# A change to a kernel

A Trainium2 kernel in raw Bass. Each change is traced through the code before it is run; then its result is given, and at the end why.

## The inputs

From the reference program:

~~~python
kernel_name = 'mk_adaln_attn_ffn_d1_seqx_r4_bd2cd5'
~~~

The reference program's inputs, by name, type and shape:

~~~text
x: float32 [16, 256, 256]
itok_B_0_8: int32 [16]
itok_B_0_15: int32 [16]
L0_cond_W1: float32 [10, 256, 64]
L0_cond_b1: float32 [10, 64]
L0_cond_W2: float32 [10, 64, 256]
L0_cond_b2: float32 [10, 256]
L0_cond_gamma: float32 [10, 256]
L0_cond_beta: float32 [10, 256]
L0_attn_segment_pos: int32 [2, 512]
L0_attn_Wq: float32 [256, 256]
L0_attn_Wk: float32 [16, 256]
L0_attn_Wv: float32 [16, 256]
L0_attn_Wf: float32 [256, 256]
L0_attn_bf: float32 [256]
L0_cond2_fc1_w: float32 [1024, 256]
L0_cond2_fc1_b: float32 [1024]
L0_cond2_fc2_w: float32 [192, 1024]
L0_cond2_fc2_b: float32 [192]
L0_cond2_experts_w: float32 [16, 64, 1024]
L0_cond2_experts_b: float32 [16, 64]
L0_ffn_w1_w: float32 [1024, 256]
L0_ffn_w1_s: float32 [1024]
L0_ffn_w2_w: float32 [1024, 256]
L0_ffn_w2_s: float32 [1024]
L0_ffn_h1_w: float32 [1024, 1024]
L0_ffn_h1_s: float32 [1024]
L0_ffn_h2_w: float32 [1024, 1024]
L0_ffn_h2_s: float32 [1024]
L0_ffn_w3_w: float32 [256, 1024]
L0_ffn_w3_s: float32 [256]
~~~

## The kernel

This version passes the check below. Parts that the changes do not touch are left out, as marked.

~~~python
from contextlib import ExitStack
import numpy as np
import concourse.bass as bass
from concourse import mybir
F32 = mybir.dt.float32
F32R = mybir.dt.float32r
BF16 = mybir.dt.bfloat16
I32 = mybir.dt.int32
U16 = mybir.dt.uint16
ALU = mybir.AluOpType
ACT = mybir.ActivationFunctionType
AX = mybir.AxisListType
P = 128
B, T, D = 16, 256, 256
KD = D // P
NT = T // P
TOK = B * T
L, A = 10, 64
NH, HD = 16, 16
NP = NH // 2
SLOT = 64
MAX_ROW = 3 * HD
SLOTS = 3
V_ROWS = ((MAX_ROW + 2, 14), (SLOT + MAX_ROW + 2, 2))
HID = 1024
KH = HID // P
E, PART = 16, 64
SHARED = D - PART
EPS = 1e-5
QSCALE = HD ** -0.5
HEAD = 1
HEAD_STARTED = "xa_split expert_split y_ready yc_split out_ready unit_mm act_ready y_stored x1_stored x1_out out_stored c12_ready low_step".split()
TW = 512
TILES = TOK // TW
BT = TW // T
# ... lines 36 to 38 left out
FFN_COLS = W3_AT + KH * D
HALF = HID // 2
KB = HALF // P
PAIRS = TOK // (2 * TW)
CHUNKS = 2 * KB
A11, A12, A22, S1, S2, S3, S4, A21 = range(8)
STORED = 7
FACTORS = (A11, A12, S2, S3, A22, S1, S4)
PRODUCTS = len(FACTORS)
P1, P2, P6, P7, P4, P5, P3 = range(PRODUCTS)
OPERANDS = 2 * PRODUCTS + 4
OP_RING = 3
W_LOADS = 2 * 2 * PRODUCTS
W_RING = 7
W_PIECES = 6
CHECKED = CHUNKS + W_PIECES
HOMES = (dict(b11=0, b12=1, b21=2, b22=3, t1=0, t2=4, t3=1, t4=2, c11=5, c21=4, c22=1, c12=2),
         dict(b11=5, b12=2, b21=4, b22=1, t1=5, t2=0, t3=2, t4=4, c11=3, c21=0, c22=2, c12=4))
def operand_home(o):
    if o < 2 * PRODUCTS:
        return HOMES[o // PRODUCTS][("b11", "b21", "t2", "t3", "t4", "t1", "b22")[o % PRODUCTS]]
    return HOMES[1][("c11", "c21", "c22", "c12")[o - 2 * PRODUCTS]]
LATE = (2, 5)
FILLS = 6
UNITS = 2 * FILLS
PIECE = FFN_COLS // W_PIECES
TWO_PAD = 1
WARM_LOADS, WARM_NORM = 9, 14
FIRST_BANKS = (4, 5, 6, 7, 4, 5, 0, 1)
def max_unit(u):
    return (0, 2 * u, 2) if u < 4 else (1, u - 4, 1)
def score_fill(f):
    if f in LATE:
        return 4 * LATE.index(f), 4, P, P
    return 2 * [0, 1, None, 2, 3][f], 2, 0, 0
def build(nc, x_t, x_tok, lang, expert, cond_w1, cond_w2, cond_vec, w_q, w_kv, w_f, b_f, ident_d, mask_d, key_row_d,
          fc1_w, fc1_b, fc2_w, fc2_b, exp_w, exp_b, ffn_d, hid_d, ffn_s, out_t):
    ctx = ExitStack()
    with ctx:
        def sb(name, shape, dt=F32, where=ctx):
            return where.enter_context(nc.sbuf_tensor(name, shape, dt))
        def sem(name):
            return ctx.enter_context(nc.semaphore(name))
        banks = [ctx.enter_context(nc.psum_tensor(f"bank{i}", [P, 512], F32)) for i in range(8)]
        ring, side, max_bank, score_bank = banks[0:2], banks[2:4], banks[4:6], banks[6:8]
        ffn_scratch = nc.dram_tensor("ffn_scratch", (P, FFN_COLS), F32).ap()
        hid_scratch = nc.dram_tensor("hid_scratch", (2, STORED, P, KB, HALF), F32).ap()
        x1_scratch = nc.dram_tensor("x1_scratch", (P, KD, TOK), F32).ap()
        y_scratch = nc.dram_tensor("y_scratch", (P, KD, TOK), F32).ap()
# ... lines 88 to 104 left out
        before_ring.close()
        w_ring = sb("w_ring", [P, W_RING, KB // 2, HALF], F32R)
        SC_W1, SC_W2, SC_H1, SC_H2 = (scales[:, i * KH:(i + 1) * KH] for i in range(4))
        SC_W3 = scales[:, 4 * KH:4 * KH + KD]
        s = {}
        for name in """
                warm_made sp_settled pool_settled dve_settled raw_loaded const_loaded ffn_copied ffn_loaded const_made ident_made row_made
                front_loaded hidden_mm hidden_out adapted_mm u_out norm_t_mm norm_t_out q_mm q_hi q_low q_moved kv_mm keys_hi keys_out kv_out v_t_mm values_out
                stats_ready moments_ready veps_ready rstd_ready norm_ready
                max_mm max_out m2_hi m2_ready max_t_mm max_t_out maxima_moved
                score_mm exp_done masked early_mm early_out late_mm late_out
                pv_t_mm recip_done att_out att_t_mm att_t_out proj_mm x1_out resid_loaded x1_stored
                phase2_over fc1_hi_made fc1_split fc2_loaded fc2_hi_made fc2_split
# ... lines 118 to 150 left out
        kv = sb("kv", [P, T], F32, one)
        q_t1 = sb("q_t1", [P, NP, T], F32R, one)
        keys1 = sb("keys1", [P, 2, T], F32R, one)
        key_row = sb("key_row", [P, 4], F32, one)
        ident_b = sb("ident_b", [P, P], BF16, one)
        mask = sb("mask", [P, 4, P], BF16, one)
# ... lines 157 to 163 left out
        q_t, keys = [q_t0, q_t1, q_t2], [keys0, keys1, keys2]
# ... lines 165 to 173 left out
        att_t = sb("att_t", [P, KD, T], F32, one)
        resid = sb("resid", [P, KD, T], F32, one)
        x1 = sb("x1", [P, KD, T], F32, one)
# ... lines 177 to 189 left out
        def g_hi(k):
            return g_parts[k // (KH // 2)][:, 0, k % (KH // 2), :]
        def g_lo(k):
            return g_parts[k // (KH // 2)][:, 1, k % (KH // 2), :]
# ... lines 194 to 200 left out
        u3 = sb("u3", [P, KB, TW], F32, three)
        sil = sb("sil", [P, 2, TW], F32, three)
        resid2 = sb("resid2", [P, 2, KD, TW], F32, three)
        outs = sb("outs", [P, KD, TW], F32, three)
        three.close()
        warm = att[:, :, :].bitcast(BF16)
        block = ctx.enter_context(nc.Block())
        def is_first(n):
            return isinstance(n, int) and n == 0
        def all_iterations(eng, iteration):
            iteration(-1, 2, True, True, False, False)
            iteration(0, 0, True, True, True, False)
            with eng.Fori(0, (B - 4) // SLOTS) as third:
                for step in (1, 2, 3):
                    iteration(SLOTS * third + step, step % SLOTS, True, True, True, True)
            iteration(B - 3, 1, True, True, True, True)
            iteration(B - 2, 2, False, True, True, True)
            iteration(B - 1, 0, False, False, True, True)
        def settle(eng, name):
            eng.sem_inc(s[name], 1)
        @block.sync
        def _(sp):
            def language(n):
                return sp.value_load(lang[0:1, bass.ds(n, 1)], min_val=0, max_val=L - 1)
            def load_inputs(n, l):
                sp.wait_ge(s["adapted_mm"], n)
                sp.dma_start(xt[:, :, :], x_t[:, :, bass.ds(n * T, T)]).then_inc(s["front_loaded"], 16)
                sp.dma_start(w1c[:, :, 0:A], cond_w1[bass.ds(l, 1)].rearrange("a p k h -> p (a k) h")).then_inc(s["front_loaded"], 16)
                sp.dma_start(w2c[:, :], cond_w2[bass.ds(l, 1)].rearrange("a p h -> p (a h)")).then_inc(s["front_loaded"], 16)
            def load_rest(n, l):
                sp.wait_ge(s["u_out"], n)
                sp.wait_ge(s["norm_t_out"], n)
                settle(sp, "sp_settled")
                sp.dma_start(xtok[:, :, :], x_tok[bass.ds(n, 1)].rearrange("a p t d -> p (a t) d")).then_inc(s["front_loaded"], 16)
                sp.dma_start(vec[:, :], cond_vec[bass.ds(l, 1)].rearrange("a p c -> p (a c)")).then_inc(s["front_loaded"], 16)
            def load_front(n):
                l = language(n)
                load_inputs(n, l)
                load_rest(n, l)
            def load_resid(b):
                if not is_first(b):
                    sp.wait_ge(s["x1_out"], HEAD + KD * b)
                sp.dma_start(resid[:, :, :], x_t[:, :, bass.ds(b * T, T)]).then_inc(s["resid_loaded"], 16)
            def move_queries(n, slot):
                sp.wait_ge(s["q_low"], n + 1)
                settle(sp, "sp_settled")
                for i, part in enumerate((q_high, q_rest, q_high)):
                    for par in range(2):
                        row = SLOT * par + HD * i
                        sp.dma_start(q_t[slot][row:row + HD, :, :].bitcast(F32), part[:, par, :].bitcast(F32)).then_inc(s["q_moved"], 16)
            def move_maxima(n, slot):
                sp.wait_ge(s["max_t_out"], n + 1)
                settle(sp, "sp_settled")
                for par in range(2):
                    for part in range(2):
                        row, at = SLOT * par + MAX_ROW + part, (2 * par + part) * NP
                        sp.dma_start(q_t[slot][row:row + 1, :, :].bitcast(F32), m_t[at:at + NP, :].bitcast(F32)).then_inc(s["maxima_moved"], 16)
            def store_x1(b):
                sp.wait_ge(s["x1_out"], HEAD + KD * (b + 1))
                sp.dma_start(x1_scratch[:, :, bass.ds(b * T, T)], x1[:, :, :]).then_inc(s["x1_stored"], 16)
            def store_ffn():
                sp.dma_start(ffn_scratch[:, :], ffn_d).then_inc(s["ffn_copied"], 16)
            def load_ffn():
                sp.wait_ge(s["ffn_copied"], 16)
                sp.dma_start(ffn_w[:, :].bitcast(F32), ffn_scratch[:, :]).then_inc(s["ffn_loaded"], 16)
            def expert_ids(t):
                return [sp.value_load(expert[0:1, t * BT + j:t * BT + j + 1], min_val=0, max_val=E - 1) for j in range(BT)]
            def load_expert(t, ids):
                if t:
                    sp.wait_ge(s["expert_split"], HEAD + BT * t)
                for j, e in enumerate(ids):
                    sp.dma_start(exp_raw[:, j], exp_w[bass.ds(e, 1)].rearrange("a p k h -> p (a k) h")).then_inc(s["expert_loaded"], 16)
            def load_expert_bias(t, ids):
                if t:
                    sp.wait_ge(s["y_ready"], HEAD + (1 + BT) * t)
                    settle(sp, "sp_settled")
                for j, e in enumerate(ids):
                    sp.dma_start(fc2_bias[SHARED - P:P, 1 + j:2 + j], exp_b[bass.ds(e, 1)].rearrange("a p o -> p (a o)")).then_inc(s["bias_loaded"], 16)
            def load_x(t):
                sp.wait_ge(s["xa_split"], HEAD + t)
                sp.dma_start(xa[:, :, :], x1_scratch[:, :, t * TW:(t + 1) * TW]).then_inc(s["xa_loaded"], 16)
            def store_y(t):
                sp.wait_ge(s["y_ready"], HEAD + (1 + BT) * (t + 1))
                sp.dma_start(y_scratch[:, :, t * TW:(t + 1) * TW], y[:, :, :]).then_inc(s["y_stored"], 16)
            def load_y(t):
                sp.wait_ge(s["yc_split"], HEAD + t)
                sp.dma_start(yc[:, :, :], y_scratch[:, :, t * TW:(t + 1) * TW]).then_inc(s["yc_loaded"], 16)
            def load_w(pair, j):
                if j >= W_RING:
                    sp.wait_ge(s["h_mm"], KB * (2 * PRODUCTS * pair + (j - W_RING) // 2 + 1))
                elif pair:
                    sp.wait_ge(s["h_mm"], KB * (2 * PRODUCTS * (pair - 1) + (j + W_LOADS - W_RING) // 2 + 1))
                layer, i = divmod(j // 2, PRODUCTS)
                k = KB // 2 * (j % 2)
                sp.dma_start(w_ring[:, j % W_RING].bitcast(F32), hid_scratch[layer, FACTORS[i], :, k:k + KB // 2, :]).then_inc(w_loaded[j % W_RING], 16)
            def load_resid2(pair):
                if pair:
                    sp.wait_ge(s["out_ready"], HEAD + 2 * KD * pair)
                for half in range(2):
                    at = (2 * pair + half) * TW
                    sp.dma_start(resid2[:, half], x1_scratch[:, :, at:at + TW]).then_inc(s["resid2_loaded"], 16)
            sp.dma_start(xt[:, :, :], x_t[:, :, 0:T]).then_inc(s["front_loaded"], 16)
            sp.dma_start(xtok[:, :, :], x_tok[0]).then_inc(s["front_loaded"], 16)
            sp.dma_start(ident[:, :], ident_d).then_inc(s["const_loaded"], 16)
            sp.dma_start(wq[:, :, :], w_q).then_inc(s["const_loaded"], 16)
            sp.dma_start(wkv[:, :, :], w_kv).then_inc(s["const_loaded"], 16)
            sp.dma_start(wf[:, :, :], w_f).then_inc(s["const_loaded"], 16)
            sp.dma_start(bf[:, :], b_f).then_inc(s["const_loaded"], 16)
            sp.dma_start(mask[:, :, :], mask_d).then_inc(s["const_loaded"], 16)
            sp.dma_start(key_row[:, :], key_row_d).then_inc(s["const_loaded"], 16)
            load_resid(0)
            for k in range(KD):
                sp.dma_start(fc1_raw[:, k, :], fc1_w[:, k]).then_inc(s["raw_loaded"], 16)
            sp.dma_start(fc1_bias[:, :], fc1_b).then_inc(s["raw_loaded"], 16)
            sp.dma_start(scales[:, :], ffn_s).then_inc(s["raw_loaded"], 16)
            load_front(1)
            sp.wait_ge(s["const_made"], 1)
            move_queries(0, 0)
            load_front(2)
            sp.wait_ge(s["const_made"], 3)
            move_queries(1, 1)
            move_maxima(0, 0)
            load_front(3)
            move_queries(2, 2)
            move_maxima(1, 1)
            for c in range(2):
# ... lines 327 to 399 left out
            sp.wait_ge(s["out_stored"], HEAD + 16 * TILES)
        @block.gpsimd
        def _(pool):
            for name in HEAD_STARTED:
                pool.sem_inc(s[name], HEAD)
            nc.gpsimd.memset(q_t[0][:, :, :].bitcast(F32), 0.0).then_inc(s["const_made"], 1)
            nc.gpsimd.memset(half[:, :], -0.5).then_inc(s["const_made"], 1)
            nc.gpsimd.memset(q_t[1][:, :, :].bitcast(F32), 0.0).then_inc(s["const_made"], 1)
            for slot in range(SLOTS):
                nc.gpsimd.memset(values[slot][:, :, :], 0.0).then_inc(s["const_made"], 1)
            pool.wait_ge(s["const_made"], 3 + SLOTS)
            for slot in range(SLOTS):
                nc.gpsimd.memset(values[slot][:, :, HD:HD + 1], 1.0).then_inc(s["const_made"], 1)
            nc.gpsimd.memset(q_t[2][:, :, :].bitcast(F32), 0.0).then_inc(s["const_made"], 1)
            nc.gpsimd.memset(ones[:, :], 1.0).then_inc(s["const_made"], 1)
            pool.wait_ge(s["const_loaded"], 112)
            nc.gpsimd.tensor_copy(ident_b[:, :], ident[:, :]).then_inc(s["ident_made"], 1)
            def rstd_of(n):
                pool.wait_ge(s["veps_ready"], n + 1)
                if is_first(n):
                    pool.wait_ge(s["const_made"], 2)
                nc.gpsimd.tensor_tensor(rstd[:, :], veps[:, :], half[:, :], ALU.pow).then_inc(s["rstd_ready"], 1)
            def causal(b, f):
                pool.wait_ge(s["exp_done"], UNITS * b + 2 * f + 2)
                settle(pool, "pool_settled")
                first = score_fill(f)[0]
                v = p1[:, first // 4] if f in LATE else p0[:, first // 2]
                v = v.rearrange("p a c t -> p (a c) t")[:, :, 0:P]
                nc.gpsimd.affine_select(out=v, in_=v, compare_op=ALU.is_ge, fill=0.0, base=0,
                                        pattern=[[0, v.shape[1]], [1, P]], channel_multiplier=-1).then_inc(s["masked"], 1)
# ... lines 430 to 458 left out
            def combine(c, i):
                if i:
                    pool.wait_ge(s["comb_made"], 4 * c + i)
                else:
                    pool.wait_ge(comb_loaded[c % 2], 32 * (c // 2 + 1))
                out, in0, in1, op = [(S1, A21, A22, ALU.add), (S2, S1, A11, ALU.subtract), (S3, A11, A21, ALU.subtract), (S4, A12, S2, ALU.subtract)][i]
                w = comb[c % 2]
                nc.gpsimd.tensor_tensor(w[:, out, :], w[:, in0, :], w[:, in1, :], op).then_inc(s["comb_made"], 1)
            rstd_of(0)
            all_iterations(pool, iteration)
            pool.wait_ge(s["score_mm"], UNITS * (B - 1))
            def cond2_tile(t):
                pool.wait_ge(s["expert_loaded"], 16 * BT * (t + 1))
                if t:
                    pool.wait_ge(s["unit_mm"], HEAD + (KH + KD) * t)
                settle(pool, "pool_settled")
                for j in range(BT):
                    nc.gpsimd.tensor_copy(fc2b_hi[:, :, j, SHARED - P:P], exp_raw[:, j]).then_inc(s["expert_hi"], 1)
                pool.wait_ge(s["expert_hi"], BT * (t + 1))
                for j in range(BT):
                    nc.gpsimd.tensor_tensor(fc2b_lo[:, :, j, SHARED - P:P], exp_raw[:, j], fc2b_hi[:, :, j, SHARED - P:P].bitcast(F32), ALU.subtract).then_inc(s["expert_split"], 1)
                if t + 2 < CHUNKS:
                    pool.wait_ge(s["act_ready"], HEAD + KH * (t + 1))
                    for i in range(4):
                        combine(t + 2, i)
            for t in range(TILES):
                cond2_tile(t)
            pool.wait_ge(s["expert_split"], HEAD + BT * TILES)
            pool.sem_inc(s["phase2_over"], 1)
        @block.scalar
        def _(act):
            def hidden(n):
                act.wait_ge(s["hidden_mm"], n + 1)
                nc.scalar.activation(h_t[0:A, :], side[0][0:A, 0:T], ACT.Relu, bias=vec[0:A, 4:5]).then_inc(s["hidden_out"], 1)
            def affine(n):
                act.wait_ge(s["norm_t_mm"], n + 1)
                for k in range(KD):
                    last = nc.scalar.activation(norm_t[:, k, :], side[0][:, k * T:(k + 1) * T], ACT.Identity,
                                                bias=vec[:, 2 + k:3 + k], scale=vec[:, k:k + 1])
                last.then_inc(s["norm_t_out"], 1)
            def queries_high(n):
                act.wait_ge(s["q_mm"], n + 1)
                if not is_first(n):
                    act.wait_ge(s["q_moved"], 96 * n)
                nc.scalar.activation(q_high[:, :, :], ring[0][:, :].rearrange("p (a t) -> p a t", a=2), ACT.Copy, scale=QSCALE).then_inc(s["q_hi"], 1)
            def keys_copied(n):
                act.wait_ge(s["kv_mm"], n + 1)
                if not is_first(n):
                    act.wait_ge(s["keys_out"], 2 * n)
                nc.scalar.activation(kv[:, :], ring[1][:, 0:T], ACT.Copy).then_inc(s["kv_out"], 1)
            def keys_high(n, slot):
                act.wait_ge(s["kv_out"], n + 1)
                for par in range(2):
                    nc.scalar.activation(keys[slot][:, par, :], kv[:, :], ACT.Identity,
                                         bias=key_row[:, 2 * par:2 * par + 1], scale=key_row[:, 2 * par + 1:2 * par + 2]).then_inc(s["keys_hi"], 1)
            def exponential(b, u):
                act.wait_ge(s["score_mm"], UNITS * b + u + 1)
                f, par = u // 2, u % 2
                first = score_fill(f)[0]
                dst = p1[:, first // 4, par] if f in LATE else p0[:, first // 2, par]
                nc.scalar.activation(dst.rearrange("p c t -> p (c t)"), score_bank[par][:, :], ACT.Exp).then_inc(s["exp_done"], 1)
            def products_out(b, late):
                act.wait_ge(s["late_mm" if late else "early_mm"], b + 1)
                g = 2 if late else 0
                nc.scalar.activation(pv[:, g:g + 2, :], ring[0 if late else 1][:, :].rearrange("p (g t) -> p g t", g=2),
                                     ACT.Copy).then_inc(s["late_out" if late else "early_out"], 1)
            def attention_out(b):
                act.wait_ge(s["att_t_mm"], b + 1)
                nc.scalar.activation(att_t[:, :, :], side[1][:, :].rearrange("p (k t) -> p k t", k=KD), ACT.Copy).then_inc(s["att_t_out"], 1)
            def maxima_out(n):
                act.wait_ge(s["max_t_mm"], n + 1)
                if not is_first(n):
                    act.wait_ge(s["maxima_moved"], 64 * n)
                nc.scalar.activation(m_t[:, :], max_bank[1][0:4 * NP, 0:T], ACT.Copy).then_inc(s["max_t_out"], 1)
            def iteration(b, slot, front, maxima, softmax, tail):
                if not softmax:
# ... lines 535 to 580 left out
            def low_halves(w):
                return w.bitcast(U16).rearrange("p (n h) -> p n h", h=2)[:, :, 0]
            def load_chunk(c):
                act.wait_ge(s["comb_stored"], 16 * (c - 1))
                act.wait_ge(s["comb_checked"], c - 1)
                act.dma_start(comb[c % 2][:, A11:A11 + 3, :], hid_d[c, :, 0:3, :]).then_inc(comb_loaded[c % 2], 16)
                act.dma_start(comb[c % 2][:, A21, :], hid_d[c, :, 3, :]).then_inc(comb_loaded[c % 2], 16)
            def store_chunk(c):
                act.wait_ge(s["comb_made"], 4 * (c + 1))
                layer, k = divmod(c, KB)
                if c:
                    act.wait_ge(s["comb_stored"], 16 * c)
                act.dma_start(hid_scratch[layer, :, :, k, :].rearrange("s p c -> p s c"), comb[c % 2][:, 0:STORED, :]).then_inc(s["comb_stored"], 16)
            def check_chunk(c):
                act.wait_ge(s["comb_made"], 4 * (c + 1))
                if c:
                    act.wait_ge(s["comb_checked"], c)
                if c > 1:
                    act.wait_ge(s["low_step"], HEAD + c - 1)
                nc.scalar.activation(junk[:, :], low_halves(comb[c % 2][:, 0:STORED, :].rearrange("p s c -> p (s c)")), ACT.Copy,
                                     accum_out=low_sums[:, c:c + 1]).then_inc(s["comb_checked"], 1)
            def check_piece(t):
                act.wait_ge(s["comb_checked"], t + 2)
                nc.scalar.activation(junk[:, 0:PIECE], low_halves(ffn_w[:, t * PIECE:(t + 1) * PIECE]), ACT.Copy,
                                     accum_out=low_sums[:, t + CHUNKS:t + CHUNKS + 1]).then_inc(s["low_step"], 1)
            l = act.value_load(lang[0:1, 0:1], min_val=0, max_val=L - 1)
            act.wait_ge(s["row_made"], 2)
            act.dma_start(w1c[:, :, 0:A], cond_w1[bass.ds(l, 1)].rearrange("a p k h -> p (a k) h")).then_inc(s["front_loaded"], 16)
            act.dma_start(w2c[:, :], cond_w2[bass.ds(l, 1)].rearrange("a p h -> p (a h)")).then_inc(s["front_loaded"], 16)
            act.dma_start(vec[:, :], cond_vec[bass.ds(l, 1)].rearrange("a p c -> p (a c)")).then_inc(s["front_loaded"], 16)
            act.wait_ge(s["warm_made"], 1)
            nc.scalar.activation(warm_row[0:1, :], warm[0:1, 1, 0:1], ACT.Relu)
            act.wait_ge(s["front_loaded"], 80)
            hidden(0)
            affine(0)
            act.wait_ge(s["const_loaded"], 112)
            queries_high(0)
            keys_copied(0)
            keys_high(0, 0)
            all_iterations(act, iteration)
            act.wait_ge(s["ffn_loaded"], 16)
            def cond2_tile(t):
                for m in range(KH):
# ... lines 624 to 636 left out
                    bank = banks[m % 6 if t else FIRST_BANKS[m]]
                    nc.scalar.activation(g_raw[:, m % 2, :], bank[:, :], ACT.Gelu, bias=fc1_bias[:, m:m + 1]).then_inc(s["raw_ready"], 1)
            for t in range(TILES):
                cond2_tile(t)
# ... lines 641 to 683 left out
            def y_high(t):
                act.wait_ge(s["yc_loaded"], 16 * (t + 1))
                act.wait_ge(s["in_mm"], 2 * KH * (t - 1))
                nc.scalar.activation(yc_hi[:, t % 2], yc[:, :, :], ACT.Copy).then_inc(s["yc_hi"], 1)
            def silu(pair, half, m):
                n = 2 * KH * pair + KH * half + m
                act.wait_ge(s["in_mm"], 2 * n + 1)
                if n >= 2:
                    act.wait_ge(s["prod_ready"], n - 1)
                nc.scalar.activation(sil[:, m % 2, :], banks[(2 * m) % 8][:, :], ACT.Silu, scale=SC_W1[:, m:m + 1]).then_inc(s["sil_ready"], 1)
            def hidden_layer(pair, layer):
                run, at, o = 2 * pair + layer, HOMES[layer], PRODUCTS * layer
                sc = (SC_H1, SC_H2)[layer]
                def first_product(m):
                    act.wait_ge(s["h_mm"], KB * (PRODUCTS * run + P1) + m + 1)
                    act.wait_ge(s["c12_ready"], HEAD + KB * run)
                    nc.scalar.activation(u2[:, m, :], banks[m][:, :], ACT.Copy).then_inc(s["p1_out"], 1)
                def gelu(block, row, m, src, made):
                    nc.scalar.activation(x_blk[:, at[block], m], src, ACT.Gelu, scale=sc[:, KB * row + m:KB * row + m + 1]).then_inc(s[made], 1)
                first_product(0)
                first_product(1)
# ... lines 705 to 751 left out
        def _(dve):
            def add_adapted(n):
                dve.wait_ge(s["adapted_mm"], n + 1)
                nc.vector.tensor_tensor(u[:, :, :], side[1][:, :].rearrange("p (t d) -> p t d", t=NT), xtok[:, :, :], ALU.add).then_inc(s["u_out"], 1)
                dve.wait_ge(s["u_out"], n + 1)
                for t in range(NT):
                    nc.vector.bn_stats(stats[:, t, :], u[:, t, :]).then_inc(s["stats_ready"], 1)
                dve.wait_ge(s["stats_ready"], NT * (n + 1))
                settle(dve, "dve_settled")
                for t in range(NT):
                    nc.vector.bn_aggr(moments[:, t, :], stats[:, t, :]).then_inc(s["moments_ready"], 1)
                dve.wait_ge(s["moments_ready"], NT * (n + 1))
                nc.vector.tensor_scalar(veps[:, :], moments[:, :, 1], EPS, None, ALU.add).then_inc(s["veps_ready"], 1)
            def normalise(n):
                dve.wait_ge(s["rstd_ready"], n + 1)
                for t in range(NT):
                    nc.vector.tensor_scalar(norm[:, t, :], u[:, t, :], moments[:, t, 0:1], rstd[:, t:t + 1],
                                            ALU.subtract, ALU.mult).then_inc(s["norm_ready"], 1)
            def keys_low(n, slot):
                dve.wait_ge(s["keys_hi"], 2 * (n + 1))
                for par, rows in enumerate((slice(32, 64), slice(96, 128))):
                    nc.vector.tensor_tensor(keys[slot][rows, par, :], kv[rows, :], keys[slot][rows, par, :].bitcast(F32),
                                            ALU.subtract).then_inc(s["keys_out"], 1)
            def queries_low(n):
                dve.wait_ge(s["q_hi"], n + 1)
                nc.vector.scalar_tensor_tensor(out=q_rest[:, :, :], in0=ring[0][:, :].rearrange("p (a t) -> p a t", a=2), scalar=QSCALE,
                                               in1=q_high[:, :, :].bitcast(F32), op0=ALU.mult, op1=ALU.subtract).then_inc(s["q_low"], 1)
            def values_of(n, slot):
                dve.wait_ge(s["v_t_mm"], n + 1)
                if n in (0, 1, 2) if isinstance(n, int) else False:
                    dve.wait_ge(s["const_made"], 3 + 2 * SLOTS)
                src, at = ring[1][:, T:2 * T].rearrange("p (t c) -> p t c", t=NT), 0
                for row, rows in V_ROWS:
                    nc.vector.tensor_copy(values[slot][:, :, at:at + rows], src[:, :, row:row + rows]).then_inc(s["values_out"], 1)
                    at += rows
            def maximum(n, u):
                dve.wait_ge(s["max_mm"], UNITS * n + u + 1)
                t, first, pairs = max_unit(u)
                nc.vector.tensor_reduce(neg_max[:, t, first:first + pairs, :].rearrange("p c a -> p (c a)"),
                                        max_bank[u % 2][:, :].rearrange("p (c k) -> p c k", c=2 * pairs),
                                        AX.X, ALU.max, negate=True).then_inc(s["max_out"], 1)
            def split_fc1(k):
                dve.wait_ge(s["raw_loaded"], 64)
                nc.vector.tensor_copy(fc1_hi[:, k, :], fc1_raw[:, k, :]).then_inc(s["fc1_hi_made"], 1)
                dve.wait_ge(s["fc1_hi_made"], k + 1)
                nc.vector.tensor_tensor(fc1_lo[:, k, :], fc1_raw[:, k, :], fc1_hi[:, k, :].bitcast(F32), ALU.subtract).then_inc(s["fc1_split"], 1)
            def split_maxima(b):
                dve.wait_ge(s["max_out"], UNITS * (b + 1))
                nm = neg_max[:, :, :, :].rearrange("p t c a -> p t a c")
                nc.vector.tensor_copy(m2[:, :, :, 0, :].bitcast(F32R), nm).then_inc(s["m2_hi"], 1)
                dve.wait_ge(s["m2_hi"], b + 1)
                nc.vector.tensor_tensor(m2[:, :, :, 1, :].bitcast(F32R), nm, m2[:, :, :, 0, :], ALU.subtract).then_inc(s["m2_ready"], 1)
            def attention(b, t):
                dve.wait_ge(s["pv_t_mm"], NT * b + t + 1)
                o = side[t][:, :].rearrange("p (h c) -> p h c", h=NH)
                nc.vector.reciprocal(recip[:, t, :], o[:, :, HD]).then_inc(s["recip_done"], 1)
                dve.wait_ge(s["recip_done"], NT * b + t + 1)
                nc.vector.tensor_tensor(att[:, t, :].rearrange("p (h c) -> p h c", h=NH), o[:, :, 0:HD],
                                        recip[:, t, :].rearrange("p (h c) -> p h c", c=1).broadcast_to([P, NH, HD]), ALU.mult).then_inc(s["att_out"], 1)
            def add_residual(b):
                dve.wait_ge(s["resid_loaded"], 16 * (b + 1))
                dve.wait_ge(s["x1_stored"], HEAD + 16 * b)
                dve.wait_ge(s["proj_mm"], b + 1)
                for m in range(KD):
                    nc.vector.scalar_tensor_tensor(out=x1[:, m, :], in0=side[0][:, m * T:(m + 1) * T], scalar=bf[:, m:m + 1], in1=resid[:, m, :],
                                                   op0=ALU.add, op1=ALU.add).then_inc(s["x1_out"], 1)
# ... lines 818 to 878 left out
            def split_fc2b():
                dve.wait_ge(s["fc2_loaded"], 16)
                dve.wait_ge(s["score_mm"], UNITS * (B - 1))
                for j in range(BT):
                    nc.vector.tensor_copy(fc2b_hi[:, :, j, 0:SHARED - P], fc2_raw[:, :, P:SHARED]).then_inc(s["fc2_hi_made"], 1)
                dve.wait_ge(s["fc2_hi_made"], BT)
                for j in range(BT):
                    nc.vector.tensor_tensor(fc2b_lo[:, :, j, 0:SHARED - P], fc2_raw[:, :, P:SHARED], fc2b_hi[:, :, j, 0:SHARED - P].bitcast(F32),
                                            ALU.subtract).then_inc(s["fc2_split"], 1)
            def split_fc2a():
                nc.vector.tensor_copy(fc2a_hi[:, :, :], fc2_raw[:, :, 0:P]).then_inc(s["fc2_hi_made"], 1)
                dve.wait_ge(s["fc2_hi_made"], 1 + BT)
                nc.vector.tensor_tensor(fc2a_lo[:, :, :], fc2_raw[:, :, 0:P], fc2a_hi[:, :, :].bitcast(F32), ALU.subtract).then_inc(s["fc2_split"], 1)
            def split_x(t):
                dve.wait_ge(s["xa_loaded"], 16 * (t + 1))
                if not is_first(t):
                    dve.wait_ge(s["unit_mm"], HEAD + (KH + KD) * (t - 1) + KH)
                nc.vector.tensor_copy(xa_hi[:, :, :], xa[:, :, :]).then_inc(s["xa_hi"], 1)
                dve.wait_ge(s["xa_hi"], t + 1)
                nc.vector.tensor_tensor(xa_lo[:, :, :], xa[:, :, :], xa_hi[:, :, :].bitcast(F32), ALU.subtract).then_inc(s["xa_split"], 1)
            nc.vector.memset(warm, 0.0).then_inc(s["warm_made"], 1)
            nc.vector.memset(w1c[:, :, :], 0.0).then_inc(s["row_made"], 1)
            nc.vector.memset(h_t[A:A + 1, :], 1.0).then_inc(s["row_made"], 1)
            dve.wait_ge(s["front_loaded"], 80)
            add_adapted(0)
            normalise(0)
            queries_low(0)
            keys_low(0, 0)
            values_of(0, 0)
            all_iterations(dve, iteration)
            def y_low(t):
                dve.wait_ge(s["yc_hi"], t + 1)
                nc.vector.tensor_tensor(yc_lo[:, t % 2], yc[:, :, :], yc_hi[:, t % 2].bitcast(F32), ALU.subtract).then_inc(s["yc_split"], 1)
            def split_first_y():
                dve.wait_ge(s["yc_loaded"], 16)
                dve.wait_ge(s["unit_mm"], HEAD + (KH + KD) * (TILES - 1) + KH)
                nc.vector.tensor_copy(yc_hi[:, 0], yc[:, :, :]).then_inc(s["yc_hi"], 1)
                y_low(0)
            def fold_low():
                dve.wait_ge(s["comb_checked"], CHUNKS)
                dve.wait_ge(s["low_step"], HEAD + W_PIECES)
                nc.vector.tensor_reduce(low_top[:, :], low_sums[:, :], AX.X, ALU.max).then_inc(s["low_step"], 1)
                dve.wait_ge(s["low_step"], HEAD + W_PIECES + 1)
                nc.vector.tensor_scalar(low_bits[:, :], low_top[:, :], 1.0, None, ALU.min).then_inc(s["bits_max"], 1)
            def cond2_tile(t, more):
                if not more:
# ... lines 925 to 944 left out
                dve.wait_ge(s["unit_mm"], HEAD + (KH + KD) * t + KH + 1)
                nc.vector.tensor_scalar(y[:, 0, :], banks[6][:, :], fc2_bias[:, 0:1], None, ALU.add).then_inc(s["y_ready"], 1)
                dve.wait_ge(s["unit_mm"], HEAD + (KH + KD) * t + KH + 2)
                for j in range(BT):
                    nc.vector.tensor_scalar(y[:, 1, j * T:(j + 1) * T], banks[7][:, j * T:(j + 1) * T], fc2_bias[:, 1 + j:2 + j], None, ALU.add).then_inc(s["y_ready"], 1)
            cond2_tile(0, True)
            with dve.Fori(1, TILES - 1) as t:
# ... lines 952 to 957 left out
            def low(pair, o, k):
                dve.wait_ge(s["op_hi"], KB * (OPERANDS * pair + o) + k + 1)
                nc.vector.tensor_tensor(op_lo[:, o % OP_RING, k], x_blk[:, operand_home(o), k], op_hi[:, o % OP_RING, k].bitcast(F32),
                                        ALU.subtract).then_inc(s["op_ready"], 1)
            def gated(pair, half, m):
                n = 2 * KH * pair + KH * half + m
                dve.wait_ge(s["sil_ready"], n + 1)
                dve.wait_ge(s["in_mm"], 2 * n + 2)
                block = HOMES[0][("b11", "b12", "b21", "b22")[2 * (m // KB) + half]]
                nc.vector.scalar_tensor_tensor(out=x_blk[:, block, m % KB], in0=banks[(2 * m + 1) % 8][:, :], scalar=SC_W2[:, m:m + 1],
                                               in1=sil[:, m % 2, :], op0=ALU.mult, op1=ALU.mult).then_inc(s["prod_ready"], 1)
            def hidden_layer(pair, layer):
                run, at, o = 2 * pair + layer, HOMES[layer], PRODUCTS * layer
                def product_done(i, m):
                    dve.wait_ge(s["h_mm"], KB * (PRODUCTS * run + i) + m + 1)
# ... lines 973 to 1043 left out
        def _(pe):
            mm = nc.tensor.matmul
            def adapter_in(n, tail):
                pe.wait_ge(s["front_loaded"], 80 * (n + 1))
                if not is_first(n):
                    pe.wait_ge(s["norm_t_out"], n)
                    if tail:
                        pe.wait_ge(s["x1_out"], HEAD + KD * (n - 3))
                for k in range(KD):
                    last = mm(side[0][:, 0:T], w1c[:, k, :], xt[:, k, :], start=k == 0, stop=k == KD - 1)
                last.then_inc(s["hidden_mm"], 1)
            def adapter_out(n, tail):
                pe.wait_ge(s["hidden_out"], n + 1)
                if not is_first(n):
                    pe.wait_ge(s["u_out"], n)
                    if tail:
                        pe.wait_ge(s["att_t_out"], n - 3)
                for t in range(NT):
                    last = mm(side[1][:, t * D:(t + 1) * D], h_t[:, t * P:(t + 1) * P], w2c[:, :], start=True, stop=True)
                last.then_inc(s["adapted_mm"], 1)
            def norm_transposed(n, tail):
                pe.wait_ge(s["norm_ready"], NT * (n + 1))
                if tail:
                    pe.wait_ge(s["att_out"], NT * (n - 3) + 1)
                for k in range(KD):
                    for t in range(NT):
                        last = nc.tensor.transpose(side[0][:, k * T + t * P:k * T + (t + 1) * P], norm[:, t, k * P:(k + 1) * P], ident[:, :])
                last.then_inc(s["norm_t_mm"], 1)
            def project_queries(n, tail):
                pe.wait_ge(s["norm_t_out"], n + 1)
                if tail:
                    pe.wait_ge(s["late_out"], n - 2)
                elif not is_first(n):
                    pe.wait_ge(s["q_low"], n)
                for m in range(KD):
                    for k in range(KD):
                        last = mm(ring[0][:, m * T:(m + 1) * T], wq[:, k, m * P:(m + 1) * P], norm_t[:, k, :], start=k == 0, stop=k == KD - 1)
                last.then_inc(s["q_mm"], 1)
            def project_keys(n, tail):
                if tail:
                    pe.wait_ge(s["early_out"], n - 2)
                elif not is_first(n):
                    pe.wait_ge(s["values_out"], 2 * n)
                for k in range(KD):
                    last = mm(ring[1][:, 0:T], wkv[:, k, :], norm_t[:, k, :], start=k == 0, stop=k == KD - 1)
                last.then_inc(s["kv_mm"], 1)
            def values_transposed(n):
                pe.wait_ge(s["kv_out"], n + 1)
                for t in range(NT):
                    last = nc.tensor.transpose(ring[1][:, T + t * P:T + (t + 1) * P], kv[:, t * P:(t + 1) * P], ident[:, :])
                last.then_inc(s["v_t_mm"], 1)
            def max_scores(n, slot, u):
                t, first, pairs = max_unit(u)
                dst = max_bank[u % 2]
                if u == 0:
                    pe.wait_ge(s["q_moved"], 96 * (n + 1))
                    pe.wait_ge(s["keys_out"], 2 * (n + 1))
                    if not is_first(n):
                        pe.wait_ge(s["max_out"], UNITS * n)
                elif u == 1 and not is_first(n):
                    pe.wait_ge(s["max_t_out"], n)
                elif u >= 2:
                    pe.wait_ge(s["max_out"], UNITS * n + u - 1)
                seen = P * (t + 1)
                for c in range(pairs):
                    mm(dst[:, 2 * c * seen:2 * (c + 1) * seen].rearrange("p (a k) -> p a k", a=2), q_t[slot][:, first + c, t * P:(t + 1) * P],
                       keys[slot][:, :, 0:seen], start=c == 0, stop=False)
                diag = dst[:, :].rearrange("p (h k) -> p h k", k=seen)[:, :, seen - P:seen]
                mm(diag, ident_b[:, :], mask[:, 0:2 * pairs, :], start=False, stop=True).then_inc(s["max_mm"], 1)
            def maxima_transposed(n):
                pe.wait_ge(s["m2_ready"], n + 1)
                for t in range(NT):
                    last = nc.tensor.transpose(max_bank[1][0:4 * NP, t * P:(t + 1) * P], m2[:, t].rearrange("p a i c -> p (a i c)"), ident[:, :])
                last.then_inc(s["max_t_mm"], 1)
            def scores(b, slot, u):
                if u == 0:
                    pe.wait_ge(s["maxima_moved"], 64 * (b + 1))
                if u >= 2 or not is_first(b):
                    pe.wait_ge(s["exp_done"], UNITS * b + u - 1)
                first, pairs, k0, q0 = score_fill(u // 2)
                par = u % 2
                mm(score_bank[par][:, :].rearrange("p (c t) -> p c t", c=pairs), keys[slot][:, par, k0:k0 + P], q_t[slot][:, first:first + pairs, q0:T],
                   start=True, stop=True).then_inc(s["score_mm"], 1)
            def products(b, slot, late, maxima):
                pe.wait_ge(s["masked"], FILLS * b + (6 if late else 3))
# ... lines 1129 to 1162 left out
            def attention_transposed(b):
                pe.wait_ge(s["att_out"], NT * (b + 1))
                for k in range(KD):
                    for t in range(NT):
                        last = nc.tensor.transpose(side[1][:, k * T + t * P:k * T + (t + 1) * P], att[:, t, k * P:(k + 1) * P], ident[:, :])
                last.then_inc(s["att_t_mm"], 1)
            def project_out(b, front):
                pe.wait_ge(s["att_t_out"], b + 1)
                if front:
                    pe.wait_ge(s["norm_t_out"], b + 4)
                for m in range(KD):
                    for k in range(KD):
                        last = mm(side[0][:, m * T:(m + 1) * T], wf[:, k, m * P:(m + 1) * P], att_t[:, k, :], start=k == 0, stop=k == KD - 1)
                last.then_inc(s["proj_mm"], 1)
            def hidden_tile(bank, m):
                cols = slice(m * P, (m + 1) * P)
                passes = [(w, v, k) for w, v in ((fc1_hi, xa_hi), (fc1_hi, xa_lo), (fc1_lo, xa_hi)) for k in range(KD)]
                for i, (w, v, k) in enumerate(passes):
                    last = mm(bank, w[:, k, cols], v[:, k, :], start=i == 0, stop=i == len(passes) - 1)
                last.then_inc(s["unit_mm"], 1)
# ... lines 1183 to 1293 left out
            def keep_warm(n):
                for _ in range(n):
                    mm(score_bank[0][:, :], warm[:, 1, 0:P], warm[:, 0, :], start=True, stop=True)
# ... lines 1297 to 1320 left out
            def cond2_tile(t, more):
# ... lines 1322 to 1331 left out
                if not more:
                    pe.wait_ge(s["raw_ready"], KH * t + 3)
                    pe.wait_ge(s["bits_max"], 1)
                    mm(banks[2][0:1, 0:1], low_bits[:, :], ones[:, :], start=True, stop=True).then_inc(s["bits_summed"], 1)
                pe.wait_ge(s["y_ready"], HEAD + (1 + BT) * t)
                pe.wait_ge(s["fc2_split"], 1 + BT)
# ... lines 1338 to 1356 left out
                def read(w):
                    return w if dt is F32R else w.bitcast(dt)
                def w_at(at, k, width, m):
                    return read(ffn_w[:, at + k * width + m * P:at + k * width + (m + 1) * P])
                def unit(bank, at, m, half):
                    for k in range(KD):
                        for v in (yc_hi, yc_lo):
                            last = mm(bank, w_at(at, k, HID, m), read(v[:, half, k, :]), start=k == 0 and v is yc_hi, stop=k == KD - 1 and v is yc_lo)
                    last.then_inc(s["in_mm"], 1)
# ... lines 1366 to 1444 left out
def tiles(a):
    a = np.ascontiguousarray(a)
    return np.ascontiguousarray(a.reshape(-1, P, a.shape[-1]).transpose(1, 0, 2))
def kernel(**inputs):
# ... lines 1449 to 1455 left out
    a["x_t"] = tiles(x.reshape(TOK, D).T)
# ... lines 1457 to 1466 left out
    a["w_q"] = tiles(g["L0_attn_Wq"].T.reshape(D, NP, 2, HD).transpose(0, 2, 3, 1).reshape(D, D))
    w_kv = z((D, P), np.float32)
    for at in (0, 16, 32, 64, 80, 96):
        w_kv[:, at:at + HD] = g["L0_attn_Wk"].T
    at = 0
    for row, rows in V_ROWS:
        w_kv[:, row:row + rows] = g["L0_attn_Wv"].T[:, at:at + rows]
        at += rows
    a["w_kv"] = tiles(w_kv)
    a["w_f"] = tiles(g["L0_attn_Wf"].T)
# ... lines 1477 to 1479 left out
    a["mask_d"] = np.broadcast_to(np.where(k > q, -1e30, 0.0), (P, 4, P)).astype(ml_dtypes.bfloat16)
    key_row = z((P, 4), np.float32)
    for par in range(2):
        key_row[SLOT * par + MAX_ROW:SLOT * par + MAX_ROW + 2, 2 * par] = -1.0
        key_row[SLOT * par:SLOT * par + MAX_ROW, 2 * par + 1] = 1.0
    a["key_row_d"] = key_row
    a["fc1_w"] = tiles(g["L0_cond2_fc1_w"].T)
    a["fc1_b"] = g["L0_cond2_fc1_b"].reshape(KH, P).T
    a["fc2_w"] = tiles(g["L0_cond2_fc2_w"].T)
    fc2_b = z((2, P, 1), np.float32)
    fc2_b.reshape(-1)[0:SHARED] = g["L0_cond2_fc2_b"]
    a["fc2_b"] = fc2_b
    a["exp_w"] = g["L0_cond2_experts_w"].reshape(E, PART, KH, P).transpose(0, 3, 2, 1)
# ... lines 1493 to 1499 left out
    for name, v in a.items():
        v = np.ascontiguousarray(v)
        arrays[f"in_{name}"] = v
        args[name] = nc.dram_tensor(f"in_{name}", v.shape, mybir.dt.from_np(v.dtype), kind="ExternalInput").ap()
    out_t = nc.dram_tensor("out_t", (P, KD, TOK), F32, kind="ExternalOutput").ap()
    build(nc, out_t=out_t, **args)
# ... lines 1506 to 1509 left out
~~~

## The check

Each version is built for the chip and then run in the instruction-level simulator with its race detector on. The run must end, and the outputs must be finite and agree with the reference within bounds. A version can fail by a data race, a semaphore race, a deadlock, NaN or inf, wrong values, a read of memory that it has not written, or a refusal by the build. The simulator fills memory that was never written with NaN and refuses most reads of bytes that still belong to an earlier tile.

## Change 1, to the kernel above

~~~diff
--- before.py
+++ after.py
@@ -21,6 +21,9 @@
 SLOT = 64
 MAX_ROW = 3 * HD
 SLOTS = 3
+BLOCK = 32
+RANKS = T // BLOCK - 1
+MASK_ROW = MAX_ROW + 2
 V_ROWS = ((MAX_ROW + 2, 14), (SLOT + MAX_ROW + 2, 2))
 HID = 1024
 KH = HID // P
@@ -71,7 +74,7 @@
     if f in LATE:
         return 4 * LATE.index(f), 4, P, P
     return 2 * [0, 1, None, 2, 3][f], 2, 0, 0
-def build(nc, x_t, x_tok, lang, expert, cond_w1, cond_w2, cond_vec, w_q, w_kv, w_f, b_f, ident_d, mask_d, key_row_d,
+def build(nc, x_t, x_tok, lang, expert, cond_w1, cond_w2, cond_vec, w_q, w_kv, w_f, b_f, ident_d, mask_d, key_row_d, rank_d,
           fc1_w, fc1_b, fc2_w, fc2_b, exp_w, exp_b, ffn_d, hid_d, ffn_s, out_t):
     ctx = ExitStack()
     with ctx:
@@ -108,7 +111,7 @@
         SC_W3 = scales[:, 4 * KH:4 * KH + KD]
         s = {}
         for name in """
-                warm_made sp_settled pool_settled dve_settled raw_loaded const_loaded ffn_copied ffn_loaded const_made ident_made row_made
+                warm_made sp_settled pool_settled dve_settled raw_loaded const_loaded rank_loaded rank_made ranks_moved ffn_copied ffn_loaded const_made ident_made row_made
                 front_loaded hidden_mm hidden_out adapted_mm u_out norm_t_mm norm_t_out q_mm q_hi q_low q_moved kv_mm keys_hi keys_out kv_out v_t_mm values_out
                 stats_ready moments_ready veps_ready rstd_ready norm_ready
                 max_mm max_out m2_hi m2_ready max_t_mm max_t_out maxima_moved
@@ -204,6 +207,7 @@
         outs = sb("outs", [P, KD, TW], F32, three)
         three.close()
         warm = att[:, :, :].bitcast(BF16)
+        rank_raw, rank = x1[0:RANKS, :, :], att_t[0:RANKS, :, :]
         block = ctx.enter_context(nc.Block())
         def is_first(n):
             return isinstance(n, int) and n == 0
@@ -241,6 +245,12 @@
                 if not is_first(b):
                     sp.wait_ge(s["x1_out"], HEAD + KD * b)
                 sp.dma_start(resid[:, :, :], x_t[:, :, bass.ds(b * T, T)]).then_inc(s["resid_loaded"], 16)
+            def move_ranks(slot):
+                sp.wait_ge(s["rank_made"], 1)
+                rows = slice(MASK_ROW, MASK_ROW + RANKS)
+                for to, part, count in ((q_t, 0, NP), (keys, 1, 2)):
+                    sp.dma_start(to[slot][rows, :, :].bitcast(F32),
+                                 rank[:, part, :].rearrange("p (c t) -> p c t", c=1).broadcast_to([RANKS, count, T])).then_inc(s["ranks_moved"], 16)
             def move_queries(n, slot):
                 sp.wait_ge(s["q_low"], n + 1)
                 settle(sp, "sp_settled")
@@ -308,16 +318,18 @@
             sp.dma_start(bf[:, :], b_f).then_inc(s["const_loaded"], 16)
             sp.dma_start(mask[:, :, :], mask_d).then_inc(s["const_loaded"], 16)
             sp.dma_start(key_row[:, :], key_row_d).then_inc(s["const_loaded"], 16)
+            sp.dma_start(rank_raw, rank_d).then_inc(s["rank_loaded"], 16)
             load_resid(0)
             for k in range(KD):
                 sp.dma_start(fc1_raw[:, k, :], fc1_w[:, k]).then_inc(s["raw_loaded"], 16)
             sp.dma_start(fc1_bias[:, :], fc1_b).then_inc(s["raw_loaded"], 16)
             sp.dma_start(scales[:, :], ffn_s).then_inc(s["raw_loaded"], 16)
             load_front(1)
-            sp.wait_ge(s["const_made"], 1)
+            sp.wait_ge(s["const_made"], 7 + 2 * SLOTS)
+            for slot in range(SLOTS):
+                move_ranks(slot)
             move_queries(0, 0)
             load_front(2)
-            sp.wait_ge(s["const_made"], 3)
             move_queries(1, 1)
             move_maxima(0, 0)
             load_front(3)
@@ -403,21 +415,24 @@
             for name in HEAD_STARTED:
                 pool.sem_inc(s[name], HEAD)
             nc.gpsimd.memset(q_t[0][:, :, :].bitcast(F32), 0.0).then_inc(s["const_made"], 1)
+            nc.gpsimd.memset(keys[0][:, :, :].bitcast(F32), 0.0).then_inc(s["const_made"], 1)
             nc.gpsimd.memset(half[:, :], -0.5).then_inc(s["const_made"], 1)
             nc.gpsimd.memset(q_t[1][:, :, :].bitcast(F32), 0.0).then_inc(s["const_made"], 1)
+            nc.gpsimd.memset(keys[1][:, :, :].bitcast(F32), 0.0).then_inc(s["const_made"], 1)
             for slot in range(SLOTS):
                 nc.gpsimd.memset(values[slot][:, :, :], 0.0).then_inc(s["const_made"], 1)
-            pool.wait_ge(s["const_made"], 3 + SLOTS)
+            pool.wait_ge(s["const_made"], 5 + SLOTS)
             for slot in range(SLOTS):
                 nc.gpsimd.memset(values[slot][:, :, HD:HD + 1], 1.0).then_inc(s["const_made"], 1)
             nc.gpsimd.memset(q_t[2][:, :, :].bitcast(F32), 0.0).then_inc(s["const_made"], 1)
+            nc.gpsimd.memset(keys[2][:, :, :].bitcast(F32), 0.0).then_inc(s["const_made"], 1)
             nc.gpsimd.memset(ones[:, :], 1.0).then_inc(s["const_made"], 1)
             pool.wait_ge(s["const_loaded"], 112)
             nc.gpsimd.tensor_copy(ident_b[:, :], ident[:, :]).then_inc(s["ident_made"], 1)
             def rstd_of(n):
                 pool.wait_ge(s["veps_ready"], n + 1)
                 if is_first(n):
-                    pool.wait_ge(s["const_made"], 2)
+                    pool.wait_ge(s["const_made"], 3)
                 nc.gpsimd.tensor_tensor(rstd[:, :], veps[:, :], half[:, :], ALU.pow).then_inc(s["rstd_ready"], 1)
             def causal(b, f):
                 pool.wait_ge(s["exp_done"], UNITS * b + 2 * f + 2)
@@ -509,8 +524,9 @@
             def keys_high(n, slot):
                 act.wait_ge(s["kv_out"], n + 1)
                 for par in range(2):
-                    nc.scalar.activation(keys[slot][:, par, :], kv[:, :], ACT.Identity,
-                                         bias=key_row[:, 2 * par:2 * par + 1], scale=key_row[:, 2 * par + 1:2 * par + 2]).then_inc(s["keys_hi"], 1)
+                    rows = slice(SLOT * par, SLOT * par + MASK_ROW)
+                    nc.scalar.activation(keys[slot][rows, par, :], kv[rows, :], ACT.Identity,
+                                         bias=key_row[rows, 2 * par:2 * par + 1], scale=key_row[rows, 2 * par + 1:2 * par + 2]).then_inc(s["keys_hi"], 1)
             def exponential(b, u):
                 act.wait_ge(s["score_mm"], UNITS * b + u + 1)
                 f, par = u // 2, u % 2
@@ -769,7 +785,7 @@
                                             ALU.subtract, ALU.mult).then_inc(s["norm_ready"], 1)
             def keys_low(n, slot):
                 dve.wait_ge(s["keys_hi"], 2 * (n + 1))
-                for par, rows in enumerate((slice(32, 64), slice(96, 128))):
+                for par, rows in enumerate((slice(32, MASK_ROW), slice(SLOT + 32, SLOT + MASK_ROW))):
                     nc.vector.tensor_tensor(keys[slot][rows, par, :], kv[rows, :], keys[slot][rows, par, :].bitcast(F32),
                                             ALU.subtract).then_inc(s["keys_out"], 1)
             def queries_low(n):
@@ -779,7 +795,7 @@
             def values_of(n, slot):
                 dve.wait_ge(s["v_t_mm"], n + 1)
                 if n in (0, 1, 2) if isinstance(n, int) else False:
-                    dve.wait_ge(s["const_made"], 3 + 2 * SLOTS)
+                    dve.wait_ge(s["const_made"], 5 + 2 * SLOTS)
                 src, at = ring[1][:, T:2 * T].rearrange("p (t c) -> p t c", t=NT), 0
                 for row, rows in V_ROWS:
                     nc.vector.tensor_copy(values[slot][:, :, at:at + rows], src[:, :, row:row + rows]).then_inc(s["values_out"], 1)
@@ -900,6 +916,8 @@
             nc.vector.memset(w1c[:, :, :], 0.0).then_inc(s["row_made"], 1)
             nc.vector.memset(h_t[A:A + 1, :], 1.0).then_inc(s["row_made"], 1)
             dve.wait_ge(s["front_loaded"], 80)
+            dve.wait_ge(s["rank_loaded"], 16)
+            nc.vector.tensor_copy(rank.bitcast(F32R), rank_raw).then_inc(s["rank_made"], 1)
             add_adapted(0)
             normalise(0)
             queries_low(0)
@@ -1098,6 +1116,8 @@
                 if u == 0:
                     pe.wait_ge(s["q_moved"], 96 * (n + 1))
                     pe.wait_ge(s["keys_out"], 2 * (n + 1))
+                    if is_first(n):
+                        pe.wait_ge(s["ranks_moved"], 32 * SLOTS)
                     if not is_first(n):
                         pe.wait_ge(s["max_out"], UNITS * n)
                 elif u == 1 and not is_first(n):
@@ -1109,7 +1129,10 @@
                     mm(dst[:, 2 * c * seen:2 * (c + 1) * seen].rearrange("p (a k) -> p a k", a=2), q_t[slot][:, first + c, t * P:(t + 1) * P],
                        keys[slot][:, :, 0:seen], start=c == 0, stop=False)
                 diag = dst[:, :].rearrange("p (h k) -> p h k", k=seen)[:, :, seen - P:seen]
-                mm(diag, ident_b[:, :], mask[:, 0:2 * pairs, :], start=False, stop=True).then_inc(s["max_mm"], 1)
+                for at in range(0, P, BLOCK):
+                    own = slice(at, at + BLOCK)
+                    last = mm(diag[own, :, own], ident_b[:, own], mask[:, 0:2 * pairs, own], start=False, stop=True)
+                last.then_inc(s["max_mm"], 1)
             def maxima_transposed(n):
                 pe.wait_ge(s["m2_ready"], n + 1)
                 for t in range(NT):
@@ -1483,6 +1506,8 @@
         key_row[SLOT * par + MAX_ROW:SLOT * par + MAX_ROW + 2, 2 * par] = -1.0
         key_row[SLOT * par:SLOT * par + MAX_ROW, 2 * par + 1] = 1.0
     a["key_row_d"] = key_row
+    block, r = np.arange(T) // BLOCK, np.arange(1, RANKS + 1)[:, None]
+    a["rank_d"] = np.stack([np.where(block < r, 1.0, 0.0), np.where(block == r, -1e30, 0.0)], 1).astype(np.float32)
     a["fc1_w"] = tiles(g["L0_cond2_fc1_w"].T)
     a["fc1_b"] = g["L0_cond2_fc1_b"].reshape(KH, P).T
     a["fc2_w"] = tiles(g["L0_cond2_fc2_w"].T)
~~~

### Trace

1. The diff, hunk by hunk.
 - Constants: BLOCK=32, RANKS=256/32-1=7, MASK_ROW=48+2=50.
 - `build` takes `rank_d`; three semaphores are added: rank_loaded, rank_made, ranks_moved.
 - `rank_raw` is x1[0:7], `rank` is att_t[0:7]; both are [7, 2, 256] views of F32 buffers.
 - sync: `move_ranks` writes rows 50..56 of q_t and keys; `rank_d` is loaded; the startup waits on const_made change to a single 13.
 - gpsimd: three memsets of keys; its const_made waits become 8 and 3.
 - scalar: `keys_high` narrows to rows 0..49 and 64..113. vector: `keys_low` narrows to 32..49 and 96..113; the `values_of` wait becomes 11; a tensor_copy makes `rank`.
 - tensor: a wait for ranks_moved >= 96; the mask matmul becomes four 32-row, 32-column matmuls. Host: `rank_d` is made.

2. const_made, counted in issue order: q_t0 1, keys0 2, half 3, q_t1 4, keys1 5, values 6 to 8, value ones 9 to 11, q_t2 12, keys2 13, ones 14. The gpsimd wait of 8 covers the values memsets before their ones columns. `rstd_of(0)` at 3 covers `half`, and it also comes after the wait of 8. `values_of` at 11 covers the ones columns. sync at 7+2*3=13 covers keys2. Each threshold matches the shifted count.

3. Does `keys_high` write before the memset of its slot has ended? keys_high(0) waits kv_out, which descends from norm_t_out, norm_ready and rstd_ready. `rstd_of(0)` is issued after the gpsimd wait of 8, so keys0 and keys1 are finished. For slot 2, the front of n=2 needs front_loaded 240, and `load_front(2)` is issued by sync after its wait of 13. Thus keys2 is finished before keys_high(2, 2). No open write remains here.

4. Do the rank DMAs collide with anything? They write partitions 50..56 after const_made 13, so after all the memsets of q_t and keys. Rows 50..56 therefore belong to the rank DMAs alone after the memset, and they survive each reuse of a slot.

5. Who reads the ranks, and when? Each slot receives two DMAs of 16, so three slots give 96 = `32 * SLOTS`, the full total. tensor waits for it at n=0, u=0, before the first use of any slot in max_scores, and scores come later still. The full sum of increments means that all the data has landed, as the Trainium skill's page "DMA: Bandwidth & Descriptors" says.

6. The borrowed buffers. rank_raw is loaded by DMA, and vector waits rank_loaded 16 before reading it. x1 is next written by add_residual(0), which waits proj_mm, downstream of max_scores(0) and so of ranks_moved, of move_ranks and of rank_made. att_t is next written by `attention_out(0)` after att_t_mm, which lies behind the same tensor wait; by then the DMAs reading `rank` have completed. Both names are allocated separately in the printed lines, in `one`. Other uses by left-out lines are not guessed at.

7. Deadlock? sync issues the rank load before `load_front(1)`, so vector's new wait is met. `load_front(1)` needs adapted_mm 1, u_out 1 and norm_t_out 1, which do not need ranks_moved. The gpsimd memsets depend on nothing but themselves up to 14. sync then passes 13 and rank_made 1, and move_queries(0,0) follows. The chain runs forward without a cycle.

8. Shapes of the DMAs. rank[:, part, :] is [7, 256], then [7, 1, 256], broadcast to [7, 8, 256] for q_t and [7, 2, 256] for keys. The step of 0 is in a source, which may repeat, and it is not in the partition dim. The destinations have equal shapes. The tensor_copy writes F32R through a bitcast, starting at partition 0.

9. Values of the mask. rank_d part 0 is 1 where the query block < r; part 1 is -1e30 where the key block == r. The summed product is -1e30 exactly when the query block is below the key block, and 0 otherwise. keys carry ranks in both par planes, while q_t has one copy, so each head gets the term once. All other products are 0 times a finite number. Previously keys_low put V rows into keys rows 50..63; the narrowed slice leaves those zero apart from the ranks. That matters, since q_t now has ones there. Rows outside the active half were zeroed by scale 0; the memset now does this.

10. Scores also receive -1e30 for future blocks: Exp gives 0, finite, and `causal` clears the same entries. Inside a block nothing changes for scores.

11. The four mask matmuls. For at=96: out is diag[96:128, :, 96:128], lhsT is ident_b[:, 96:128], rhs is mask[:, 0:2*pairs, 96:128]. The result at [m, h, j] is mask[96+m, h, 96+j], the block's own triangle. For u<4: seen=128, 4 heads, N=128. For u>=4: seen=256, 2 heads, N=64. Off-diagonal blocks come from the ranks, so the triangle is complete.

12. Do they accumulate? The first matmul with start=c==0 clears the whole bank over four quadrants, and the pair matmuls set the bits of all 512 columns. A write with start=False then adds. The skill's page "PSUM — Partial Sum Buffer" allows different column tiles in one bank on disjoint partitions. K stays 128, so these are not separate row tiles.

13. Is the inc on the last matmul alone enough? The skill's page "TensorE: Matmul & The Clock Gate" says that matmuls complete in program order, packed ones included. Each unit still raises max_mm by one, so `UNITS * n + u + 1` still holds.

14. Operand legality. Output starts 0, 32, 64 and 96 with M=32 are column tile positions on that same page; 96 is new among the printed matmuls. Whether the builder derives position 96 unaided is not shown. Scalar starts 0 and 64 with 50 rows and vector starts 32 and 96 with 18 rows stay inside their quadrants' spans, and inputs share the start partitions.

15. Weighing: the counts, the orders and the algebra close. The riskiest new access is the mask matmul writing `diag[own, :, own]` at partition 96; the earlier start clearing the bank and in-order completion with `last.then_inc` close its data side, and the column tile rule closes its position. A refusal by the build at that operand is the main remaining doubt. The forecast is a pass.

Verdict before the run: it passes the check (chance of passing: 70 in 100).

### Result

The version passed the check. It also gave the right result on a Trainium2 chip.

## Why change 1 passed

A near version failed with a semaphore race:

~~~text
SemaphoreRace: SP (I-149) increments semaphore 108:ranks_moved from 32 to 48 and is not ordered after PE (I-6091)'s wait for it >= 32, which can be met by SP (I-103) (incremented it to 16), SP (I-104) (incremented it to 32) and also by SP (I-104) (incremented it to 32) and this update: on hardware the wait may pass after either.
~~~

From that version to this one:

~~~diff
--- before.py
+++ after.py
@@ -326,12 +326,9 @@
             sp.dma_start(scales[:, :], ffn_s).then_inc(s["raw_loaded"], 16)
             load_front(1)
-            sp.wait_ge(s["const_made"], 2)
-            move_ranks(0)
+            sp.wait_ge(s["const_made"], 7 + 2 * SLOTS)
+            for slot in range(SLOTS):
+                move_ranks(slot)
             move_queries(0, 0)
             load_front(2)
-            sp.wait_ge(s["const_made"], 5)
-            move_ranks(1)
-            sp.wait_ge(s["const_made"], 7 + 2 * SLOTS)
-            move_ranks(2)
             move_queries(1, 1)
             move_maxima(0, 0)
@@ -1120,6 +1117,6 @@
                     pe.wait_ge(s["q_moved"], 96 * (n + 1))
                     pe.wait_ge(s["keys_out"], 2 * (n + 1))
-                    if isinstance(n, int) and n < 2:
-                        pe.wait_ge(s["ranks_moved"], 32 * (1 if n == 0 else SLOTS))
+                    if is_first(n):
+                        pe.wait_ge(s["ranks_moved"], 32 * SLOTS)
                     if not is_first(n):
                         pe.wait_ge(s["max_out"], UNITS * n)
@@ -1135,5 +1132,5 @@
                 for at in range(0, P, BLOCK):
                     own = slice(at, at + BLOCK)
-                    last = mm(diag[own, :, own], ident_b[:, own], mask[:, 0:2 * pairs, own], start=False, stop=at + BLOCK == P)
+                    last = mm(diag[own, :, own], ident_b[:, own], mask[:, 0:2 * pairs, own], start=False, stop=True)
                 last.then_inc(s["max_mm"], 1)
             def maxima_transposed(n):
~~~

The easiest place to break is the count on `ranks_moved`. All six rank DMAs raise that one semaphore by 16 each, and the count that the tensor engine waits for orders them before its reads.

Here `if is_first(n): pe.wait_ge(s["ranks_moved"], 32 * SLOTS)` asks for 96, which is 6 × 16, the semaphore's whole total. No smaller set of increments can meet it, and no increment can come later. The single wait also stands before the first read of any slot.

The near version waited for `32 * (1 if n == 0 else SLOTS)`, so 32 at n=0, while `move_ranks(1)` was issued further down the sync queue with nothing holding it until that wait had passed or until the two DMAs of slot 0 had completed. The message reports this: I-149 raises the count from 32 to 48, unordered after PE I-6091's wait for 32. I-149 is likely the first DMA of slot 1, and I-103 and I-104 the two of slot 0.

The deciding rule is in the message and also in the Trainium skill's "DMA: Bandwidth & Descriptors": with several DMAs in flight on one semaphore, a later one's engine completions can fill the count before an earlier one has landed. A partial total that a later slot's unordered DMA can help to meet therefore proves nothing about slot 0. Grouping the three moves behind `s["const_made"], 7 + 2 * SLOTS` serves the memsets of all slots; it would not alone have made a wait of 32 safe.

The trace in hindsight. The forecast was right. Step 5 decided it: three slots of two DMAs of 16 make 96, "the full total", and, with nothing ordering one slot's DMAs after another's, no smaller count of `ranks_moved` shows that the data has landed. It did not try a smaller threshold, which is where the near version failed. The recount agrees on these: keys2 is the 13th increment of `const_made`, the gpsimd wait is 8, the mask matmuls have N of 128 and 64. The result settles step 14's doubt: the build accepts the output at partition 96, and the chip's result was right. Step 6 left other uses of `x1` and `att_t` in unprinted lines open, and step 14 rested on an unknown of the builder.

To carry over. When several DMAs raise one semaphore, check that each wait asks for the sum of every increment that can be in flight by then, except those ordered after the increments that it counts; a wait for only the first slot's share can be met by a later slot's DMA that is ordered neither after the wait nor after that share.
